# Reordering the loads issued by the sync engine: edge stream, table clearing, constants, z tables and x windows

A Trainium2 kernel in raw Bass, reviewed for correctness before it was run.

## The reference

~~~python
import numpy as np
import jax
import jax.numpy as jnp
def _softmax(x, axis=-1):
    return jax.nn.softmax(x, axis=axis)
def _gelu(x):
    return jax.nn.gelu(x, approximate=True)
def _silu(x):
    return jax.nn.silu(x)
def _sigmoid(x):
    return jax.nn.sigmoid(x)
def _layernorm(x, axis=-1, eps=1e-05):
    m = jnp.mean(x, axis=axis, keepdims=True)
    v = jnp.var(x, axis=axis, keepdims=True)
    return (x - m) / jnp.sqrt(v + eps)
def _scatter_add(tgt, idx, src, axis=0):
    return tgt.at[idx].add(src)
def _segment_sum(src, seg, n):
    return jax.ops.segment_sum(src, seg, n)
kernel_name = 'mk_gnn_preln_d1_gnn_r8_6732b0'
def setup_inputs(seed: int=0):
    np.random.seed(seed)
    _w = jnp.asarray
    def _rec_inputs():
        import jax
        import jax.numpy as jnp
        _gk = jax.random.key(seed)
        x = -0.0003713 + 1 * jax.random.normal(jax.random.fold_in(_gk, 1), (12500, 256), jnp.float32)
        _s = jax.random.randint(jax.random.fold_in(_gk, 2), (100000,), 0, 12500, jnp.int32)
        _d = jax.random.randint(jax.random.fold_in(_gk, 3), (100000,), 0, 12500, jnp.int32)
        _loop = jnp.arange(12500, dtype=jnp.int32)
        src = jnp.concatenate([_s, _d, _loop])
        dst = jnp.concatenate([_d, _s, _loop])
        _o = jnp.argsort(dst, stable=True)
        src = src[_o]
        dst = dst[_o]
        edge_attr_128 = 9.41057e-06 + 1 * jax.random.normal(jax.random.fold_in(_gk, 11), (212500, 128), jnp.float32)
        node_vec1 = jax.random.uniform(jax.random.fold_in(_gk, 13), (12500, 1), jnp.float32, 0.0, 0.999973)
        node_vec1_n2 = jax.random.uniform(jax.random.fold_in(_gk, 14), (12500, 1), jnp.float32, 0.0, 0.999973)
        return (x, src, dst, edge_attr_128, node_vec1, node_vec1_n2)
    x, src, dst, edge_attr_128, node_vec1, node_vec1_n2 = _rec_inputs()
    def _L0_gnn_setup():
        import jax, jax.numpy as jnp
        import numpy as np
        NUM_NODES = 6250
        NUM_EDGES = 200000
        NODE_DIM = 256
        EDGE_DIM = 128
        MAX_IN_DEGREE = 512
        MAX_OUT_DEGREE = 512
        key = jax.random.key(seed)
        ks = jax.random.split(key, 12)
        x = jax.random.normal(ks[0], (NUM_NODES, NODE_DIM), dtype=jnp.float32)
        edge_index = jax.random.randint(ks[1], (2, NUM_EDGES), 0, NUM_NODES, dtype=jnp.int64 if jax.config.read('jax_enable_x64') else jnp.int32)
        edge_attr = jax.random.normal(ks[2], (NUM_EDGES, EDGE_DIM), dtype=jnp.float32)
        voronoi_values = jax.random.uniform(ks[3], (NUM_NODES, 1), dtype=jnp.float32)
        centralities = jax.random.uniform(ks[4], (NUM_NODES, 1), dtype=jnp.float32)
        z_in = jax.random.normal(ks[5], (MAX_IN_DEGREE, NODE_DIM), dtype=jnp.float32)
        z_out = jax.random.normal(ks[6], (MAX_OUT_DEGREE, NODE_DIM), dtype=jnp.float32)
        W_cent = jax.random.normal(ks[7], (1, NODE_DIM), dtype=jnp.float32) * 0.5
        b_cent = jnp.zeros((NODE_DIM,), dtype=jnp.float32)
        W_vor = jax.random.normal(ks[8], (1, NODE_DIM), dtype=jnp.float32) * 0.5
        b_vor = jnp.zeros((NODE_DIM,), dtype=jnp.float32)
        W_sum = jax.random.normal(ks[9], (EDGE_DIM, NODE_DIM), dtype=jnp.float32) * (1.0 / np.sqrt(EDGE_DIM))
        b_sum = jnp.zeros((NODE_DIM,), dtype=jnp.float32)
        return {'x': x, 'edge_index': edge_index, 'edge_attr': edge_attr, 'voronoi_values': voronoi_values, 'centralities': centralities, 'z_in': z_in, 'z_out': z_out, 'W_cent': W_cent, 'b_cent': b_cent, 'W_vor': W_vor, 'b_vor': b_vor, 'W_sum': W_sum, 'b_sum': b_sum}
    _L0_gnn_all = _L0_gnn_setup()
    _L0_gnn_in = {k: v for k, v in _L0_gnn_all.items() if k in ('z_in', 'z_out', 'W_cent', 'b_cent', 'W_vor', 'b_vor', 'W_sum', 'b_sum')}
    del _L0_gnn_all
    return {'x': x, 'src': src, 'dst': dst, 'edge_attr_128': edge_attr_128, 'node_vec1': node_vec1, 'node_vec1_n2': node_vec1_n2, 'L0_gnn_z_in': _L0_gnn_in['z_in'], 'L0_gnn_z_out': _L0_gnn_in['z_out'], 'L0_gnn_W_cent': _L0_gnn_in['W_cent'], 'L0_gnn_b_cent': _L0_gnn_in['b_cent'], 'L0_gnn_W_vor': _L0_gnn_in['W_vor'], 'L0_gnn_b_vor': _L0_gnn_in['b_vor'], 'L0_gnn_W_sum': _L0_gnn_in['W_sum'], 'L0_gnn_b_sum': _L0_gnn_in['b_sum']}
def reference(x, src, dst, edge_attr_128, node_vec1, node_vec1_n2, L0_gnn_z_in, L0_gnn_z_out, L0_gnn_W_cent, L0_gnn_b_cent, L0_gnn_W_vor, L0_gnn_b_vor, L0_gnn_W_sum, L0_gnn_b_sum):
    import jax
    import jax.numpy as jnp
    def _L0_gnn_ref(x, edge_index, edge_attr, voronoi_values, centralities, z_in, z_out, W_cent, b_cent, W_vor, b_vor, W_sum, b_sum):
        import jax, jax.numpy as jnp
        import numpy as np
        NUM_NODES = 6250
        NUM_EDGES = 200000
        NODE_DIM = 256
        EDGE_DIM = 128
        MAX_IN_DEGREE = 512
        MAX_OUT_DEGREE = 512
        num_nodes = x.shape[0]
        src = edge_index[0]
        dst = edge_index[1]
        ones = jnp.ones_like(src, dtype=jnp.int32)
        in_deg = jnp.minimum(jax.ops.segment_sum(ones, dst, num_segments=num_nodes), MAX_IN_DEGREE - 1)
        out_deg = jnp.minimum(jax.ops.segment_sum(ones, src, num_segments=num_nodes), MAX_OUT_DEGREE - 1)
        edge_proj = edge_attr @ W_sum + b_sum
        sum3d = jax.ops.segment_sum(edge_proj, src, num_segments=num_nodes)
        cent_term = jax.nn.sigmoid(centralities @ W_cent + b_cent)
        vor_term = jax.nn.sigmoid(voronoi_values @ W_vor + b_vor)
        return x + z_in[in_deg] + z_out[out_deg] + cent_term + vor_term + sum3d
    edge_index = jnp.stack([src, dst])
    h = jnp.maximum(_layernorm(x, axis=-1), 0.0)
    x = x + _L0_gnn_ref(h, edge_index, edge_attr_128, node_vec1, node_vec1_n2, L0_gnn_z_in, L0_gnn_z_out, L0_gnn_W_cent, L0_gnn_b_cent, L0_gnn_W_vor, L0_gnn_b_vor, L0_gnn_W_sum, L0_gnn_b_sum)
    return x
_drawn_inputs = setup_inputs
def setup_inputs(seed=0):
    import zlib
    import numpy as np
    out = dict(_drawn_inputs(seed))
    spreads = {'L0_gnn_b_cent': (0.0, 2.0), 'L0_gnn_b_vor': (0.0, 2.0), 'L0_gnn_b_sum': (0.0, 0.1)}
    factors = {'node_vec1': 8.0, 'node_vec1_n2': 8.0, 'L0_gnn_W_cent': 4.116, 'L0_gnn_W_vor': 4.361}
    for name, (base, spread) in spreads.items():
        noise = np.random.default_rng([zlib.crc32(name.encode()), seed]).standard_normal(out[name].shape)
        drawn = base * np.exp(spread * noise) if base else spread * noise
        out[name] = jnp.asarray(drawn.astype(out[name].dtype))
    for name, factor in factors.items():
        out[name] = (out[name] * factor).astype(out[name].dtype)
    return out
~~~

## The kernel before

This version passed the check below.

~~~python
from contextlib import ExitStack
import concourse.bass as bass
from concourse import mybir
ALU = mybir.AluOpType
ACT = mybir.ActivationFunctionType
F32 = mybir.dt.float32
BF16 = mybir.dt.bfloat16
I32 = mybir.dt.int32
P = 128
TABLES = 5
QUAD = 4
LOAD_TILES = 10
EDGE_SLOTS = 4
SUM_SLOTS = 4
NODE_P = 125
WIDE_P = 112
TAIL_WINDOWS = 7
X_WINDOWS = 10
GROUP = 32
EPS = 1e-5
def gnn_kernel(nc, x, src, dst, edge, cent, vor, z_in, z_out, w_cent, b_cent, w_vor, b_vor, w_sum, b_sum,
               tables, out):
    N, D = x.shape
    E, F = edge.shape
    DEG = z_in.shape[0]
    KZ = DEG // P
    FULL = E // P
    REST = E - FULL * P
    NT = FULL + (REST > 0)
    NQ = -(-NT // QUAD)
    NW = N // NODE_P
    ROWS = tables[0].shape[0]
    assert N == NW * NODE_P and NODE_P <= P and NW <= P and ROWS == NW * P >= N + P and F == P
    assert REST > 0 and FULL % LOAD_TILES == 0 and DEG % P == 0
    assert NW % X_WINDOWS == 0
    NTP = NQ * QUAD
    NLOAD = FULL // LOAD_TILES
    ZERO_COPIES = 8
    ZERO_COLS = NW * F // ZERO_COPIES
    tail_sizes = [2]
    while sum(tail_sizes) < NW:
        left = NW - sum(tail_sizes)
        tail_sizes.append(min(TAIL_WINDOWS, left - 2) if left > 2 else left)
    tail_start = [sum(tail_sizes[:c]) for c in range(len(tail_sizes) + 1)]
    NTAIL = len(tail_sizes)
    table_of = [0] * 4 + [0, 1] * 4 + [0, 1, 2] * 4 + [0, 1, 2, 3] * 4
    table_of += [i % TABLES for i in range(NT - len(table_of))]
    turn = [table_of[:i].count(t) for i, t in enumerate(table_of)]
    def tiles(q):
        return range(min(QUAD, NT - q * QUAD))
    side = [[] for _ in range(NQ)]
    HIST_SLOTS = NQ // 2
    for h in range(NQ):
        side[h // 2].append(("hist", h))
    for w in range(NW):
        side[HIST_SLOTS - NW + w].append(("stats", w))
    side[HIST_SLOTS].append(("degrees", 0))
    for w in range(NW + 1):
        side[HIST_SLOTS + 1 + 2 * w].append(("node", w))
    assert not side[NQ - 1]
    with ExitStack() as ctx:
        def sb(name, shape, dt=F32):
            return ctx.enter_context(nc.sbuf_tensor(name, shape, dt))
        def sem(name):
            return ctx.enter_context(nc.semaphore(name))
        base = sb("base", [P, NW, D])
        edge_ring = sb("edge_ring", [P, EDGE_SLOTS * LOAD_TILES * F])
        edge_last = sb("edge_last", [P, F])
        summed = sb("summed", [P, SUM_SLOTS, QUAD * F])
        same = sb("same", [P, 2, QUAD * P])
        index_area = sb("index_area", [P, 4 * NTP])
        src_i = index_area[:, 0:NT].bitcast(I32)
        key_f = index_area[:, NTP:2 * NTP]
        halves = index_area[:, 2 * NTP:4 * NTP].bitcast(BF16).rearrange("p (k t) -> p k t", k=4)
        scratch = sb("scratch", [P, 5 * 512])
        dst_i = scratch[:, 0:NT].bitcast(I32)
        z_f = scratch[:, 0:2 * KZ * D]
        pre = scratch[:, 0:1024].rearrange("p (b n) -> p b n", b=2)
        gate = scratch[:, 1024:2048].rearrange("p (b n) -> p b n", b=2)
        normed = scratch[:, 2048:2560].rearrange("p (b n) -> p b n", b=2)
        z_parts = sb("z_parts", [P, 3, 2 * KZ * D], BF16)
        zeros = z_parts[:, :, :].rearrange("p a b -> p (a b)").bitcast(F32)[:, 0:ZERO_COLS]
        hot_hi = sb("hot_hi", [P, 2, P, 2, QUAD], BF16)
        hot_lo = sb("hot_lo", [P, 2, NW, 2, QUAD], BF16)
        z_hot = sb("z_hot", [P, 2, 2, KZ, NODE_P], BF16)
        ident = sb("ident", [P, P])
        ident_b = sb("ident_b", [P, P], BF16)
        weigh_bits = sb("weigh_bits", [P, P // GROUP], I32)
        look_bits = sb("look_bits", [P, P // GROUP], I32)
        weigh, look = weigh_bits[:, :].bitcast(F32), look_bits[:, :].bitcast(F32)
        seen = sb("seen", [P, 2, QUAD, P // GROUP])
        iota_hi = sb("iota_hi", [P, P, 2, QUAD], BF16)
        iota_lo = sb("iota_lo", [P, NW, 2, QUAD], BF16)
        dummy_i = sb("dummy_i", [P, 1], I32)
        dummy = sb("dummy_row", [P, 1])
        bins = sb("bins", [P, KZ])
        earlier = sb("earlier", [P, 2, QUAD])
        divert = sb("divert", [P, 2, QUAD])
        vec_cols = sb("vec_cols", [P, 2, NW])
        rows_b = sb("rows_b", [P, 5, D])
        w_sb = sb("w_sb", [P, D])
        stats = sb("stats", [P, 2, 6])
        meanvar = sb("meanvar", [P, NW, 2])
        rstd = sb("rstd", [P, 3, NW])
        shift = sb("shift", [P, NW])
        outdeg = sb("outdeg", [P, NW])
        degc = sb("degc", [P, 2, NW])
        pair = scratch[:, 0:4 * F].rearrange("p (b n) -> p b n", b=2)
        sumT = scratch[:, 4 * F:6 * F].rearrange("p (b n) -> p b n", b=2)
        tail = [edge_ring[:, 0:TAIL_WINDOWS * TABLES * F], index_area[:, 0:TAIL_WINDOWS * TABLES * F]]
        tail = [t.rearrange("p (w t f) -> p w t f", t=TABLES, f=F) for t in tail]
        bank = [ctx.enter_context(nc.psum_tensor(f"bank{i}", [P, 512], F32)) for i in range(8)]
        ps_src = bank[0:2]
        ps_sum = bank[2:4]
        ps_out_count, ps_in_count = bank[4][:, 0:NW], bank[5][:, 0:NW]
        ps_deg = [bank[6], bank[4]]
        ps_z = [bank[7], bank[5]]
        ps_seen = [b[:, 0:QUAD * (P // GROUP)].rearrange("p (t g) -> p t g", t=QUAD) for b in ps_src]
        ps_sumT = bank[0:2]
        ps_y = bank[2:4]
        s_idx_in = [sem("s_src_in"), sem("s_dst_in")]
        s_const_in = sem("s_const_in")
        s_z_in = sem("s_z_in")
        s_zeroed = [sem(f"s_zeroed{i}") for i in range(2)]
        s_edge = [sem(f"s_edge{i}") for i in range(EDGE_SLOTS)]
        s_edge_last = sem("s_edge_last")
        s_x = [sem(f"s_x{i}") for i in range(NW // X_WINDOWS)]
        s_scatter = [sem(f"s_scatter{t}") for t in range(TABLES)]
        s_tail = [sem(f"s_tail{i}") for i in range(2)]
        s_out = sem("s_out")
        s_made = sem("s_made")
        s_fill = sem("s_fill")
        s_cleared = sem("s_cleared")
        s_keys = sem("s_keys")
        s_chain = sem("s_chain")
        s_srow = sem("s_srow")
        s_same = sem("s_same")
        s_seen = sem("s_seen")
        s_rows = sem("s_rows")
        s_comb = sem("s_comb")
        s_evac = sem("s_evac")
        s_hot = sem("s_hot")
        s_count = sem("s_count")
        s_mean = sem("s_mean")
        s_var = sem("s_var")
        s_root = sem("s_root")
        s_deg = sem("s_deg")
        s_degrow = sem("s_degrow")
        s_zhot = sem("s_zhot")
        s_z = sem("s_z")
        s_pre = sem("s_pre")
        s_norm = sem("s_norm")
        s_gate = sem("s_gate")
        s_node = sem("s_node")
        s_pair = sem("s_pair")
        s_sumT = sem("s_sumT")
        s_sumT_sb = sem("s_sumT_sb")
        s_y = sem("s_y")
        s_fin = sem("s_fin")
        def load_of(w):
            return max(c for c in range(NTAIL) if tail_start[c] <= w)
        def edges_of(g):
            s = g % EDGE_SLOTS
            n = LOAD_TILES * F
            return edge_ring[:, s * n:(s + 1) * n], edge[0:FULL * P, :].rearrange(
                "(p t) f -> p (t f)", p=P)[:, g * n:(g + 1) * n]
        def by_partition(ap):
            return ap.rearrange("(p w) d -> p w d", w=NW)
        def store(act, c):
            w0, w1 = tail_start[c:c + 2]
            act.wait_ge(s_fin, w1)
            for p0, p1 in ((0, WIDE_P), (WIDE_P, NODE_P)):
                act.dma_start(by_partition(out)[p0:p1, w0:w1, :], base[p0:p1, w0:w1, :]).then_inc(s_out, 16)
        block = ctx.enter_context(nc.Block())
        @block.sync
        def _(sp):
            sp.dma_start(src_i[:, 0:FULL], src[0:FULL * P].rearrange("(p t) -> p t", p=P)).then_inc(s_idx_in[0], 16)
            def load(g):
                a, b = edges_of(g)
                sp.dma_start(a, b).then_inc(s_edge[g % EDGE_SLOTS], 16)
            load(0)
            sp.wait_ge(s_cleared, 1)
            pieces = [(t, a) for t in range(TABLES) for a in range(ZERO_COPIES)]
            for n, (t, a) in enumerate(pieces):
                if n >= 2:
                    sp.wait_ge(s_zeroed[n % 2], 16 * (n // 2))
                table = tables[t].rearrange("r f -> (r f)").rearrange("(p a c) -> p a c", p=P, a=ZERO_COPIES)
                sp.dma_start(table[:, a, :], zeros).then_inc(s_zeroed[n % 2], 16)
                if n == 1:
                    sp.dma_start(dst_i[:, 0:FULL], dst[0:FULL * P].rearrange("(p t) -> p t", p=P)).then_inc(s_idx_in[1], 16)
                if n % 8 == 7 and n // 8 + 1 < EDGE_SLOTS:
                    load(n // 8 + 1)
            sp.wait_ge(s_cleared, 4)
            sp.dma_start(edge_last[0:REST, :], edge[FULL * P:E, :]).then_inc(s_edge_last, 16)
            for k, v in enumerate((cent, vor)):
                sp.dma_start(vec_cols[0:NODE_P, k, :], v.rearrange("(p w) o -> p (w o)", w=NW)).then_inc(s_const_in, 16)
            for k, v in enumerate((w_cent, w_vor, b_cent, b_vor, b_sum)):
                row = v if k < 2 else v.rearrange("(o d) -> o d", o=1)
                sp.dma_start(rows_b[:, k, :], row[0].partition_broadcast(P)).then_inc(s_const_in, 16)
            sp.dma_start(w_sb[:, :], w_sum).then_inc(s_const_in, 16)
            sp.wait_ge(s_keys, 2)
            for k, z in enumerate((z_in, z_out)):
                sp.dma_start(z_f[:, k * KZ * D:(k + 1) * KZ * D].rearrange("p (c d) -> p c d", c=KZ),
                             z.rearrange("(c p) d -> p c d", p=P)).then_inc(s_z_in, 16)
            for g in range(EDGE_SLOTS, NLOAD):
                i, r = divmod(g, 4)
                if r == 0 and 0 < i <= len(s_x):
                    i -= 1
                    w0, w1 = i * X_WINDOWS, (i + 1) * X_WINDOWS
                    for p0, p1 in ((0, WIDE_P), (WIDE_P, NODE_P)):
                        sp.dma_start(base[p0:p1, w0:w1, :], by_partition(x)[p0:p1, w0:w1, :]).then_inc(s_x[i], 16)
                sp.wait_ge(s_comb, ((g - EDGE_SLOTS + 1) * LOAD_TILES - 1) // QUAD + 1)
                load(g)
            sp.wait_ge(s_comb, NQ)
            sp.wait_ge(s_rows, NQ)
            sp.wait_ge(s_count, NQ)
            for t in range(TABLES):
                sp.wait_ge(s_scatter[t], 16 * table_of.count(t))
            for c in range(NTAIL):
                w0, w1 = tail_start[c:c + 2]
                if c >= 2:
                    sp.wait_ge(s_sumT, tail_start[c - 1])
                for t in range(TABLES):
                    sp.dma_start(tail[c % 2][:, 0:w1 - w0, t, :], by_partition(tables[t])[:, w0:w1, :]).then_inc(s_tail[c % 2], 16)
            sp.wait_ge(s_out, 16 * 2 * NTAIL)
        @block.gpsimd
        def _(pool):
            g = nc.gpsimd
            g.iota(dummy_i[:, :], pattern=[[0, 1]], base=N, channel_multiplier=1).then_inc(s_made, 1)
            g.memset(ident[:, :], 0.0).then_inc(s_fill, 1)
            g.memset(weigh_bits[:, :], 0).then_inc(s_fill, 1)
            g.memset(look_bits[:, :], 0).then_inc(s_fill, 1)
            pool.wait_ge(s_fill, 3)
            fills = 3
            for a in range(P // GROUP):
                r = slice(a * GROUP, (a + 1) * GROUP)
                for bits, step in ((weigh_bits, -2), (look_bits, 2)):
                    g.iota(bits[r, a:a + 1], pattern=[[0, 1]], base=127 << 23,
                           channel_multiplier=step << 23).then_inc(s_fill, 1)
                    fills += 1
                    pool.wait_ge(s_fill, fills)
            g.affine_select(out=ident[:, :], in_=ident[:, :], compare_op=ALU.not_equal, fill=1.0, base=0,
                            pattern=[[-1, P]], channel_multiplier=1).then_inc(s_made, 1)
            g.iota(iota_hi[:, :, :, :], pattern=[[P, P], [0, 2 * QUAD]], base=0, channel_multiplier=0,
                   allow_small_or_imprecise_dtypes=True).then_inc(s_made, 1)
            g.iota(iota_lo[:, :, :, :], pattern=[[1, NW], [0, 2 * QUAD]], base=0, channel_multiplier=0,
                   allow_small_or_imprecise_dtypes=True).then_inc(s_made, 1)
            g.iota(bins[:, :], pattern=[[P, KZ]], base=0, channel_multiplier=1,
                   allow_small_or_imprecise_dtypes=True).then_inc(s_made, 1)
            for q in range(NQ):
                pool.wait_ge(s_rows, q + 1)
                pool.wait_ge(s_evac, q + 1)
                for i in range(len(tiles(q))):
                    c = q * QUAD + i
                    t = table_of[c]
                    if turn[c] == 0:
                        for half in s_zeroed:
                            pool.wait_ge(half, 16 * (t + 1) * ZERO_COPIES // 2)
                    else:
                        pool.wait_ge(s_scatter[t], 16 * turn[c])
                    g.indirect_dma_start(tables[t][:, :], bass.IndirectOffsetOnAxis(src_i[:, c:c + 1], 0),
                                         summed[:, q % SUM_SLOTS, i * F:(i + 1) * F], None,
                                         compute_op=ALU.add).then_inc(s_scatter[t], 16)
        @block.vector
        def _(dve):
            v = nc.vector
            chained = [0]
            def link(ins):
                chained[0] += 1
                ins.then_inc(s_chain, 1)
                dve.wait_ge(s_chain, chained[0])
            v.memset(zeros, 0.0).then_inc(s_cleared, 1)
            dve.wait_ge(s_made, 1)
            v.tensor_copy(src_i[:, FULL:NT], dummy_i[:, :]).then_inc(s_cleared, 1)
            v.tensor_copy(dst_i[:, FULL:NT], dummy_i[:, :]).then_inc(s_cleared, 1)
            v.memset(edge_last[:, :], 0.0).then_inc(s_cleared, 1)
            v.tensor_copy(dummy[:, :], dummy_i[:, :])
            dve.wait_ge(s_made, 5)
            v.tensor_copy(ident_b[:, :], ident[:, :])
            for a in range(1, P // GROUP):
                link(v.memset(look[a * GROUP:(a + 1) * GROUP, 0:a], 4.0 ** GROUP))
            work = base[:, 0:4 * (NTP // D + 1), :].rearrange("p a b -> p (a b)")
            work_i, quot, rest, over = (work[:, k * NTP:k * NTP + NT] for k in range(4))
            work_i = work_i.bitcast(I32)
            def keys(k):
                whole = (src_i, dst_i)[k]
                dve.wait_ge(s_idx_in[k], 32)
                link(v.tensor_scalar(rest, whole, -(NW - 1) / 2, 1.0 / NW, ALU.add, ALU.mult))
                link(v.tensor_copy(work_i, rest))
                link(v.tensor_copy(quot, work_i))
                link(v.scalar_tensor_tensor(out=rest, in0=quot, scalar=-float(NW), in1=whole,
                                            op0=ALU.mult, op1=ALU.add))
                link(v.tensor_scalar(over, rest, float(NW), None, ALU.is_ge))
                link(v.tensor_tensor(quot, quot, over, ALU.add))
                link(v.scalar_tensor_tensor(out=rest, in0=over, scalar=-float(NW), in1=rest,
                                            op0=ALU.mult, op1=ALU.add))
                if k == 0:
                    link(v.scalar_tensor_tensor(out=key_f[:, 0:NT], in0=quot, scalar=float(P), in1=rest,
                                                op0=ALU.mult, op1=ALU.add))
                v.tensor_copy(halves[:, 2 + k, 0:NT], rest)
                v.tensor_scalar(halves[:, k, 0:NT], quot, float(P), None, ALU.mult).then_inc(s_keys, 1)
                dve.wait_ge(s_keys, k + 1)
            keys(0)
            def mark(ins):
                chained[0] += 1
                ins.then_inc(s_chain, 1)
                return chained[0]
            def need(count):
                dve.wait_ge(s_chain, count)
            def quad(q):
                n = len(tiles(q))
                c = q * QUAD
                dve.wait_ge(s_srow, q + 1)
                if q >= 2:
                    dve.wait_ge(s_comb, q - 1)
                v.tensor_tensor(same[:, q % 2, 0:n * P].rearrange("p (t j) -> p t j", t=n),
                                ps_src[q % 2][:, 0:n * P].rearrange("p (t j) -> p t j", t=n),
                                key_f[:, c:c + n].unsqueeze(2).to_broadcast([P, n, P]),
                                ALU.is_equal).then_inc(s_same, 1)
            def rows(q):
                n, b, c = len(tiles(q)), q % 2, q * QUAD
                dve.wait_ge(s_comb, q + 1)
                v.tensor_tensor(seen[:, b, 0:n, :], ps_seen[b][:, 0:n, :],
                                look.unsqueeze(1).to_broadcast([P, n, P // GROUP]), ALU.mult).then_inc(s_seen, 1)
                yield
                dve.wait_ge(s_seen, q + 1)
                m = mark(v.tensor_reduce(earlier[:, b, 0:n], seen[:, b, 0:n, :], mybir.AxisListType.X, ALU.add))
                yield
                need(m)
                if q >= 2:
                    dve.wait_ge(s_rows, q - 1)
                m = mark(v.tensor_scalar(divert[:, b, 0:n], earlier[:, b, 0:n], 2.0, dummy[:, 0:1],
                                         ALU.is_ge, ALU.mult))
                yield
                need(m)
                v.tensor_tensor(src_i[:, c:c + n], divert[:, b, 0:n], src_i[:, c:c + n],
                                ALU.max).then_inc(s_rows, 1)
            def hist(h):
                if h >= 2:
                    dve.wait_ge(s_count, h - 1)
                n, c = len(tiles(h)), h * QUAD
                for hot, iota, k, bins_ in ((hot_hi, iota_hi, 0, P), (hot_lo, iota_lo, 2, NW)):
                    last = v.tensor_tensor(hot[:, h % 2, :, :, 0:n],
                                           halves[:, k:k + 2, c:c + n].unsqueeze(1).to_broadcast([P, bins_, 2, n]),
                                           iota[:, :, :, 0:n], ALU.is_equal)
                    if k == 0:
                        yield
                last.then_inc(s_hot, 1)
                yield
            def stat(w):
                if w % X_WINDOWS == 0:
                    i = w // X_WINDOWS
                    dve.wait_ge(s_x[i], 32)
                if w >= 2:
                    dve.wait_ge(s_mean, w - 1)
                m = mark(v.bn_stats(stats[0:NODE_P, w % 2, :], base[0:NODE_P, w, :]))
                yield
                need(m)
                v.bn_aggr(meanvar[0:NODE_P, w, :], stats[0:NODE_P, w % 2, :]).then_inc(s_mean, 1)
                yield
                if w == NW - 1:
                    dve.wait_ge(s_mean, NW)
                    v.tensor_scalar(rstd[0:NODE_P, 0, :], meanvar[0:NODE_P, :, 1], EPS, None, ALU.add).then_inc(s_var, 1)
            def z_split():
                dve.wait_ge(s_z_in, 32)
                for half in s_zeroed:
                    dve.wait_ge(half, 16 * TABLES * ZERO_COPIES // 2)
                link(v.tensor_copy(z_parts[:, 0, :], z_f))
                link(v.tensor_tensor(z_f, z_f, z_parts[:, 0, :], ALU.subtract))
                link(v.tensor_copy(z_parts[:, 1, :], z_f))
                link(v.tensor_tensor(z_f, z_f, z_parts[:, 1, :], ALU.subtract))
                link(v.tensor_copy(z_parts[:, 2, :], z_f))
            def degrees():
                z_split()
                dve.wait_ge(s_count, NQ)
                v.tensor_copy(outdeg[:, :], ps_out_count)
                v.tensor_scalar(degc[:, 0, :], ps_in_count, DEG - 1.0, None, ALU.min)
                v.tensor_scalar(degc[:, 1, :], ps_out_count, DEG - 1.0, None, ALU.min)
                dve.wait_ge(s_root, 1)
                link(v.reciprocal(rstd[0:NODE_P, 2, :], rstd[0:NODE_P, 1, :]))
                v.scalar_tensor_tensor(out=shift[0:NODE_P, :], in0=meanvar[0:NODE_P, :, 0], scalar=-1.0,
                                       in1=rstd[0:NODE_P, 2, :], op0=ALU.mult, op1=ALU.mult).then_inc(s_deg, 1)
                dve.wait_ge(s_deg, 1)
                dve.wait_ge(s_const_in, 16 * 8)
            def node_args(w):
                b = w % 2
                if w >= 2:
                    dve.wait_ge(s_gate, w - 1)
                for k in range(2):
                    last = v.scalar_tensor_tensor(out=pre[0:NODE_P, b, k * D:(k + 1) * D], in0=rows_b[0:NODE_P, k, :],
                                                  scalar=vec_cols[0:NODE_P, k, w:w + 1], in1=rows_b[0:NODE_P, 2 + k, :],
                                                  op0=ALU.mult, op1=ALU.add)
                    if k == 0:
                        yield
                last.then_inc(s_pre, 1)
                yield
                dve.wait_ge(s_degrow, w + 1)
                if w >= 2:
                    dve.wait_ge(s_z, w - 1)
                for k in range(2):
                    last = v.tensor_tensor(z_hot[:, b, k, :, :],
                                           ps_deg[b][:, k * P:k * P + NODE_P].unsqueeze(1).to_broadcast([P, KZ, NODE_P]),
                                           bins[:, :].unsqueeze(2).to_broadcast([P, KZ, NODE_P]), ALU.is_equal)
                    if k == 0:
                        yield
                last.then_inc(s_zhot, 1)
                yield
            def node_sum(w):
                b = w % 2
                acc = base[0:NODE_P, w, :]
                dve.wait_ge(s_norm, w + 1)
                m = mark(v.tensor_tensor(acc, acc, normed[0:NODE_P, b, :], ALU.add))
                dve.wait_ge(s_gate, w + 1)
                for part in (gate[0:NODE_P, b, 0:D], gate[0:NODE_P, b, D:2 * D]):
                    yield
                    need(m)
                    m = mark(v.tensor_tensor(acc, acc, part, ALU.add))
                yield
                need(m)
                m = mark(v.scalar_tensor_tensor(out=acc, in0=rows_b[0:NODE_P, 4, :], scalar=outdeg[0:NODE_P, w:w + 1],
                                                in1=acc, op0=ALU.mult, op1=ALU.add))
                yield
                need(m)
                dve.wait_ge(s_z, w + 1)
                v.tensor_tensor(acc, ps_z[b][0:NODE_P, 0:D], acc, ALU.add).then_inc(s_node, 1)
                yield
            def in_turn(*works):
                works = list(works)
                while works:
                    works = [x for x in works if next(x, "done") != "done"]
            def side_work(q):
                for what, i in side[q]:
                    if what == "hist":
                        yield from hist(i)
                    elif what == "stats":
                        yield from stat(i)
                    elif what == "degrees":
                        degrees()
                    else:
                        works = ([node_args(i)] if i < NW else []) + ([node_sum(i - 1)] if i > 0 else [])
                        while works:
                            works = [x for x in works if next(x, "done") != "done"]
                            yield
            quad(0)
            for q in range(NQ):
                if q + 1 < NQ:
                    quad(q + 1)
                if q == 0:
                    keys(1)
                in_turn(rows(q), side_work(q))
            def finish(w):
                dve.wait_ge(s_y, w + 1)
                v.tensor_tensor(base[0:NODE_P, w, :], ps_y[w % 2][0:NODE_P, 0:D], base[0:NODE_P, w, :], ALU.add).then_inc(s_fin, 1)
            dve.wait_ge(s_node, NW)
            for w in range(NW):
                c = load_of(w)
                dve.wait_ge(s_tail[c % 2], 16 * TABLES * (c // 2 + 1))
                if w >= 2:
                    dve.wait_ge(s_sumT, w - 1)
                part = tail[c % 2][:, w - tail_start[c], 0:4, :].rearrange("p t f -> p (t f)")
                v.tensor_tensor(pair[:, w % 2, :], part[:, 0:2 * F], part[:, 2 * F:4 * F], ALU.add).then_inc(s_pair, 1)
                if w >= 2:
                    finish(w - 2)
            finish(NW - 2)
            finish(NW - 1)
        @block.scalar
        def _(act):
            a = nc.scalar
            act.wait_ge(s_cleared, 3)
            for k, (v, to) in enumerate(((src, src_i), (dst, dst_i))):
                act.dma_start(to[0:REST, FULL:NT], v[FULL * P:E].rearrange("(p t) -> p t", t=1)).then_inc(s_idx_in[k], 16)
            for q in range(NQ):
                n = len(tiles(q))
                act.wait_ge(s_comb, q + 1)
                if q >= SUM_SLOTS:
                    for i in range(QUAD):
                        c = (q - SUM_SLOTS) * QUAD + i
                        act.wait_ge(s_scatter[table_of[c]], 16 * (turn[c] + 1))
                a.activation(summed[:, q % SUM_SLOTS, 0:n * F], ps_sum[q % 2][:, 0:n * F], ACT.Copy).then_inc(s_evac, 1)
                for what, i in side[q]:
                    if what == "degrees":
                        act.wait_ge(s_var, 1)
                        a.activation(rstd[0:NODE_P, 1, :], rstd[0:NODE_P, 0, :], ACT.Sqrt).then_inc(s_root, 1)
                    elif what == "node" and i < NW:
                        b = i % 2
                        if i == 0:
                            act.wait_ge(s_deg, 1)
                        if i >= 2:
                            act.wait_ge(s_node, i - 1)
                        a.activation(normed[0:NODE_P, b, :], base[0:NODE_P, i, :], ACT.Relu, bias=shift[0:NODE_P, i:i + 1],
                                     scale=rstd[0:NODE_P, 2, i:i + 1]).then_inc(s_norm, 1)
                        act.wait_ge(s_pre, i + 1)
                        a.activation(gate[0:NODE_P, b, :], pre[0:NODE_P, b, :], ACT.Sigmoid).then_inc(s_gate, 1)
            for w in range(NW):
                act.wait_ge(s_sumT, w + 1)
                if w >= 2:
                    act.wait_ge(s_y, w - 1)
                a.activation(sumT[:, w % 2, :], ps_sumT[w % 2][:, 0:P], ACT.Copy).then_inc(s_sumT_sb, 1)
                c = load_of(w)
                if c > 0 and w == tail_start[c] + 1:
                    store(act, c - 1)
            store(act, NTAIL - 1)
        @block.tensor
        def _(pe):
            t_ = nc.tensor
            def spread(q):
                if q >= 2:
                    pe.wait_ge(s_seen, q - 1)
                for t in tiles(q):
                    c = q * QUAD + t
                    for k, part in enumerate((0, 2)):
                        last = t_.matmul(ps_src[q % 2][:, t * P:(t + 1) * P],
                                         halves[:, part, c:c + 1].to_broadcast([P, P]),
                                         ident_b[:, :], start=(k == 0), stop=(k == 1))
                last.then_inc(s_srow, 1)
            def combine(q):
                pe.wait_ge(s_same, q + 1)
                if q >= 2:
                    pe.wait_ge(s_evac, q - 1)
                for t in tiles(q):
                    c = q * QUAD + t
                    if c < FULL:
                        g = c // LOAD_TILES
                        if t == 0 or c % LOAD_TILES == 0:
                            pe.wait_ge(s_edge[g % EDGE_SLOTS], 16 * (g // EDGE_SLOTS + 1))
                        at = (g % EDGE_SLOTS) * LOAD_TILES + c % LOAD_TILES
                        row = edge_ring[:, at * F:(at + 1) * F]
                    else:
                        pe.wait_ge(s_edge_last, 16)
                        row = edge_last[:, :]
                    t_.matmul(ps_sum[q % 2][:, t * F:(t + 1) * F], same[:, q % 2, t * P:(t + 1) * P], row,
                              start=True, stop=True)
                    last = t_.matmul(ps_seen[q % 2][:, t, :], same[:, q % 2, t * P:(t + 1) * P], weigh,
                                     start=True, stop=True)
                last.then_inc(s_comb, 1)
            def count(h):
                pe.wait_ge(s_hot, h + 1)
                for t in tiles(h):
                    for k, acc in enumerate((ps_out_count, ps_in_count)):
                        c = h * QUAD + t
                        last = t_.matmul(acc, hot_hi[:, h % 2, :, k, t], hot_lo[:, h % 2, :, k, t],
                                         start=(c == 0), stop=(c == NT - 1))
                last.then_inc(s_count, 1)
            def spread_degrees(w):
                if w >= 2:
                    pe.wait_ge(s_zhot, w - 1)
                for k in range(2):
                    last = t_.matmul(ps_deg[w % 2][:, k * P:k * P + NODE_P], degc[:, k, w:w + 1].to_broadcast([P, P]),
                                     ident[:, 0:NODE_P], start=True, stop=True)
                last.then_inc(s_degrow, 1)
            def pick_z(w):
                pe.wait_ge(s_zhot, w + 1)
                if w >= 2:
                    pe.wait_ge(s_node, w - 1)
                b, n = w % 2, 0
                for k in range(2):
                    for c in range(KZ):
                        for part in range(3):
                            at = (k * KZ + c) * D
                            last = t_.matmul(ps_z[b][0:NODE_P, 0:D], z_hot[:, b, k, c, :], z_parts[:, part, at:at + D],
                                             start=(n == 0), stop=(n == 6 * KZ - 1))
                            n += 1
                last.then_inc(s_z, 1)
            pe.wait_ge(s_keys, 1)
            pe.wait_ge(s_made, 5)
            spread(0)
            spread(1)
            for q in range(NQ):
                combine(q)
                for what, i in side[q - 1] if q > 0 else ():
                    if what == "hist":
                        count(i)
                    elif what == "degrees":
                        pe.wait_ge(s_deg, 1)
                        spread_degrees(0)
                    elif what == "node" and i < NW:
                        if i + 1 < NW:
                            spread_degrees(i + 1)
                        pick_z(i)
                if q + 2 < NQ:
                    spread(q + 2)
            def transpose_sum(w):
                pe.wait_ge(s_pair, w + 1)
                if w >= 2:
                    pe.wait_ge(s_sumT_sb, w - 1)
                c = load_of(w)
                parts = [pair[:, w % 2, 0:F], pair[:, w % 2, F:2 * F]]
                parts += [tail[c % 2][:, w - tail_start[c], t, :] for t in range(4, TABLES)]
                for k, part in enumerate(parts):
                    last = t_.matmul(ps_sumT[w % 2][:, 0:P], part, ident[:, :],
                                     start=(k == 0), stop=(k == len(parts) - 1))
                last.then_inc(s_sumT, 1)
            def project(w):
                pe.wait_ge(s_sumT_sb, w + 1)
                if w >= 2:
                    pe.wait_ge(s_fin, w - 1)
                t_.matmul(ps_y[w % 2][0:NODE_P, 0:D], sumT[:, w % 2, 0:NODE_P], w_sb[:, :], start=True, stop=True).then_inc(s_y, 1)
            transpose_sum(0)
            for w in range(NW):
                if w + 1 < NW:
                    transpose_sum(w + 1)
                project(w)
_INS = ['x', 'src', 'dst', 'edge_attr_128', 'node_vec1', 'node_vec1_n2', 'L0_gnn_z_in', 'L0_gnn_z_out',
        'L0_gnn_W_cent', 'L0_gnn_b_cent', 'L0_gnn_W_vor', 'L0_gnn_b_vor', 'L0_gnn_W_sum', 'L0_gnn_b_sum']
def kernel(**inputs):
    import numpy as _np
    import concourse.bacc as _bacc
    from concourse import mybir as _mybir
    from concourse.bass_utils import run_bass_kernel_spmd as _run
    nc = _bacc.Bacc("TRN2", target_bir_lowering=False, num_devices=1)
    arrays, aps = {}, {}
    for name in _INS:
        a = _np.ascontiguousarray(inputs[name])
        arrays[f"in_{name}_dram"] = a
        aps[name] = nc.dram_tensor(f"in_{name}_dram", a.shape, _mybir.dt.from_np(a.dtype), kind="ExternalInput").ap()
    n, d = inputs['x'].shape
    f = inputs['edge_attr_128'].shape[1]
    out = nc.dram_tensor("out_0_dram", (n, d), _mybir.dt.float32, kind="ExternalOutput").ap()
    tables = [nc.dram_tensor(f"table{t}", (n // NODE_P * P, f), _mybir.dt.float32).ap() for t in range(TABLES)]
    gnn_kernel(nc, aps['x'], aps['src'], aps['dst'], aps['edge_attr_128'], aps['node_vec1_n2'], aps['node_vec1'],
               aps['L0_gnn_z_in'], aps['L0_gnn_z_out'], aps['L0_gnn_W_cent'], aps['L0_gnn_b_cent'],
               aps['L0_gnn_W_vor'], aps['L0_gnn_b_vor'], aps['L0_gnn_W_sum'], aps['L0_gnn_b_sum'], tables, out)
    r = _run(nc, [arrays], core_ids=[0])
    return r.results[0]["out_0_dram"]
~~~

## The change

The edge stream should run ahead without a pause, so each cleared scatter table is now followed by one edge load through a helper that waits for its ring slot. Transfers that are needed only much later, namely the z tables, the constants with the last edge tile, and the ten groups of x windows, move into a list. One entry of the list is issued after every fourth edge load, so that the early queue carries only what the pipeline needs at once.

~~~diff
--- before.py
+++ after.py
@@ -1,5 +1,6 @@
 from contextlib import ExitStack
+from functools import partial
 import concourse.bass as bass
 from concourse import mybir
 ALU = mybir.AluOpType
 ACT = mybir.ActivationFunctionType
@@ -177,8 +178,12 @@
             sp.dma_start(src_i[:, 0:FULL], src[0:FULL * P].rearrange("(p t) -> p t", p=P)).then_inc(s_idx_in[0], 16)
             def load(g):
                 a, b = edges_of(g)
                 sp.dma_start(a, b).then_inc(s_edge[g % EDGE_SLOTS], 16)
+            def feed(g):
+                if g >= EDGE_SLOTS:
+                    sp.wait_ge(s_comb, ((g - EDGE_SLOTS + 1) * LOAD_TILES - 1) // QUAD + 1)
+                load(g)
             load(0)
             sp.wait_ge(s_cleared, 1)
             pieces = [(t, a) for t in range(TABLES) for a in range(ZERO_COPIES)]
             for n, (t, a) in enumerate(pieces):
@@ -187,31 +192,34 @@
                 table = tables[t].rearrange("r f -> (r f)").rearrange("(p a c) -> p a c", p=P, a=ZERO_COPIES)
                 sp.dma_start(table[:, a, :], zeros).then_inc(s_zeroed[n % 2], 16)
                 if n == 1:
                     sp.dma_start(dst_i[:, 0:FULL], dst[0:FULL * P].rearrange("(p t) -> p t", p=P)).then_inc(s_idx_in[1], 16)
-                if n % 8 == 7 and n // 8 + 1 < EDGE_SLOTS:
-                    load(n // 8 + 1)
-            sp.wait_ge(s_cleared, 4)
-            sp.dma_start(edge_last[0:REST, :], edge[FULL * P:E, :]).then_inc(s_edge_last, 16)
-            for k, v in enumerate((cent, vor)):
-                sp.dma_start(vec_cols[0:NODE_P, k, :], v.rearrange("(p w) o -> p (w o)", w=NW)).then_inc(s_const_in, 16)
-            for k, v in enumerate((w_cent, w_vor, b_cent, b_vor, b_sum)):
-                row = v if k < 2 else v.rearrange("(o d) -> o d", o=1)
-                sp.dma_start(rows_b[:, k, :], row[0].partition_broadcast(P)).then_inc(s_const_in, 16)
-            sp.dma_start(w_sb[:, :], w_sum).then_inc(s_const_in, 16)
-            sp.wait_ge(s_keys, 2)
-            for k, z in enumerate((z_in, z_out)):
-                sp.dma_start(z_f[:, k * KZ * D:(k + 1) * KZ * D].rearrange("p (c d) -> p c d", c=KZ),
-                             z.rearrange("(c p) d -> p c d", p=P)).then_inc(s_z_in, 16)
-            for g in range(EDGE_SLOTS, NLOAD):
-                i, r = divmod(g, 4)
-                if r == 0 and 0 < i <= len(s_x):
-                    i -= 1
-                    w0, w1 = i * X_WINDOWS, (i + 1) * X_WINDOWS
-                    for p0, p1 in ((0, WIDE_P), (WIDE_P, NODE_P)):
-                        sp.dma_start(base[p0:p1, w0:w1, :], by_partition(x)[p0:p1, w0:w1, :]).then_inc(s_x[i], 16)
-                sp.wait_ge(s_comb, ((g - EDGE_SLOTS + 1) * LOAD_TILES - 1) // QUAD + 1)
-                load(g)
+                if a == ZERO_COPIES - 1:
+                    feed(t + 1)
+            def constants():
+                sp.wait_ge(s_cleared, 4)
+                sp.dma_start(edge_last[0:REST, :], edge[FULL * P:E, :]).then_inc(s_edge_last, 16)
+                for k, v in enumerate((cent, vor)):
+                    sp.dma_start(vec_cols[0:NODE_P, k, :], v.rearrange("(p w) o -> p (w o)", w=NW)).then_inc(s_const_in, 16)
+                for k, v in enumerate((w_cent, w_vor, b_cent, b_vor, b_sum)):
+                    row = v if k < 2 else v.rearrange("(o d) -> o d", o=1)
+                    sp.dma_start(rows_b[:, k, :], row[0].partition_broadcast(P)).then_inc(s_const_in, 16)
+                sp.dma_start(w_sb[:, :], w_sum).then_inc(s_const_in, 16)
+            def z_tables():
+                sp.wait_ge(s_keys, 2)
+                for k, z in enumerate((z_in, z_out)):
+                    sp.dma_start(z_f[:, k * KZ * D:(k + 1) * KZ * D].rearrange("p (c d) -> p c d", c=KZ),
+                                 z.rearrange("(c p) d -> p c d", p=P)).then_inc(s_z_in, 16)
+            def x_windows(i):
+                sp.wait_ge(s_keys, 2)
+                w0, w1 = i * X_WINDOWS, (i + 1) * X_WINDOWS
+                for p0, p1 in ((0, WIDE_P), (WIDE_P, NODE_P)):
+                    sp.dma_start(base[p0:p1, w0:w1, :], by_partition(x)[p0:p1, w0:w1, :]).then_inc(s_x[i], 16)
+            later = [z_tables, constants] + [partial(x_windows, i) for i in range(len(s_x))]
+            for g in range(TABLES + 1, NLOAD):
+                feed(g)
+                if g % 4 == 0 and later:
+                    later.pop(0)()
             sp.wait_ge(s_comb, NQ)
             sp.wait_ge(s_rows, NQ)
             sp.wait_ge(s_count, NQ)
             for t in range(TABLES):
~~~

## The check

The check is the build for the chip, then a run in the instruction-level simulator with its race detector on. The run must end, and the outputs must be finite and agree with the reference within bounds. The ways it can end:

A. it passes
B. a data race: two accesses to the same memory (SBUF, PSUM or DRAM) that nothing orders, a PSUM bank conflict among them
C. a semaphore race: a wait that different increments can meet, or an increment or clear that is not ordered with a wait and can change what the wait sees
D. deadlock or hang: instructions wait on each other for ever, whether the build finds the cycle, the simulator stops, or the run times out
E. NaN or inf turns up in an output or on the way
F. wrong values: finite, but they differ from the reference by more than the check allows
G. a read of memory that was never written or still holds another tile's data, or an access out of bounds
H. the build refuses the kernel: no space, an operand or instruction that the hardware rules do not allow, or a check of the builder such as low-precision accumulation
I. the chip stops the program with an error

## The review, before the run

Sizes: NT = 1661, FULL = 1660, NQ = 416, NW = 100, NLOAD = 166, ten `s_x` semaphores. Only the sync engine's program changes. The risks are a wait placed ahead of work that its own condition needs, a load that is lost, and a deadline missed by a later transfer.

**Least trusted: waits inside the clearing loop.** `feed(t + 1)` runs for t = 0..4, so loads 4 and 5 now sit in that loop with a wait on `s_comb`.
- `feed(4)` waits for (10-1)//4+1 = 3 and holds back the clearing of table 4. `feed(5)` waits for 19//4+1 = 5, after all 40 pieces have been issued.
- Combines 0..4 cover tiles 0..19, which need edge loads 0 and 1 only. Both are issued earlier.
- `combine(4)` needs `s_evac` >= 3. ACT waits for scatters only from `q >= SUM_SLOTS`, so evacuations 0..3 need no table.
- `quad(4)` needs `spread(4)`, hence `s_seen` >= 3. That comes from `rows(2)`, which waits on PE and DVE only.
- `keys(1)` needs the dst load issued at n == 1 and ACT's remainder load. Both come before `feed(4)`.
- `hist` at trip q needs counts up to 2q, which PE issues after `combine(q)`. No sync transfer is involved.
- Table 4 is first used at tile 44 (quad 11), and table 3 at tile 27. Tables 0..3 are issued before `feed(4)`.

No cycle is found. `feed(6)` wants `s_comb` >= 8. `combine(7)` needs evacuation 5, hence the scatters of quad 1 into tables 0 and 1, which are cleared.

**Edge ring.** `load(0)`, `feed(1..5)` and `range(TABLES + 1, NLOAD)` give loads 0..165 once each. The formula for slot reuse is unchanged. Load 4 overwrites tiles 0..9, last read by combine 2, and 3 is the required count. Load 5 overwrites tiles 10..19, last read by combine 4, and 5 is the required count. PE has waited for the previous full 16 on each `s_edge`, so one transfer per semaphore is in flight. This agrees with the Trainium skill's page on DMA, which asks for one semaphore per slot in flight.

**Deferred list.** Twelve entries are popped at g = 8, 12, ..., 52, and the loop reaches 164, so none is left over.
- `z_tables` at g = 8: it writes `scratch` over `dst_i`. `sp.wait_ge(s_keys, 2)` orders it after the DVE reads and, through DVE, after the fill of `dst_i` and ACT's remainder load. It no longer follows the `s_cleared` >= 4 wait, but the DVE program order behind `s_keys` covers that. It is used at slot 208.
- `constants` at g = 12: `s_cleared` >= 4 still guards `edge_last`. The eight increments match `16 * 8`. They are used at slot 208, and `edge_last` at quad 415.
- `x_windows(i)` at g = 16+4i: the wait before it is 129//4+1+10i = 33+10i combines. `stat(10i)` runs at slot 108+10i, so it is always about 75 quads ahead. The last group is issued at count 123 and needed at slot 198.
- DVE's `work` covers `base` windows 0..27, which x groups 0, 1 and 2 overwrite. `x_windows` repeats the `s_keys` >= 2 wait, so both key passes are over.
- Each `s_x[i]` receives two increments of 16, and `stat` waits for 32.

**Clearing.** The two-deep `s_zeroed` chain is unchanged, and its counts of 320 per half still match `z_split`, so `z_parts` cannot overwrite `zeros` while it is being read. Pool's waits per table still match 16*(t+1)*4.

**Final use of constants.** `project` reads `w_sb` without its own wait. DVE waits on `s_const_in` in `degrees` before any `s_pair`, and PE waits on `s_pair`. This holds as before.

**Python.** `partial` is imported and binds `i` at construction, so the ten entries differ. Shapes, dtypes and arithmetic are unchanged, and no PSUM bank is touched.

Chances: A 93%, B 2%, C 1%, D 2%, E 0.3%, F 0.7%, G 0.5%, H 0.4%, I 0.1%.
Forecast: A

## The result

The version passed the check.

## Which parts matter

Each of these was run through the same check:

- the change without its part at lines 191 to 213 (from `if n % 8 == 7 and n // 8 + 1 < EDGE_SLOTS:`) of the kernel before: passed the check

## Why

The change alters only the sync engine's program: the order of its transfers and waits, with an `s_keys` wait added before each group of x windows. It holds because every wait that moved can still be met, and every moved transfer still arrives before its user.

**Waits inside the clearing loop.** In code order, `feed(4)` sits after the 32 pieces of tables 0 to 3 and before the 8 pieces of table 4. It waits for `s_comb` >= (10-1)//4+1 = 3. Combines 0 to 2 need edge loads 0 and 1 and no scatter, because ACT waits for scatters only under `if q >= SUM_SLOTS:`. `feed(5)` follows all 40 pieces and waits for 19//4+1 = 5, which is met the same way. Table 4 is first used at tile 44, in quad 11.

The room here is finite. Tile 40, in quad 10, reads load 4, so a wait of 11 or more before `load(4)` could not be met. Had `feed` lost its `EDGE_SLOTS` term, `feed(4)` would have asked for 49//4+1 = 13. Sync would stop before `load(4)`, PE would stop in `combine(10)` for that load, and neither could go on (not run).

**Ring slots.** Load 4 overwrites tiles 0 to 9, which combine 2 reads last. Load 5 overwrites tiles 10 to 19, which combine 4 reads last. The waits of 3 and 5 are exactly those counts. A bare `load(t + 1)` in the loop would have let load 4 write slot 0 while PE could still be reading it (not run).

**Each load once.** `load(0)`, `feed(1)` to `feed(5)` and `range(TABLES + 1, NLOAD)` give 0 to 165. With the old start `EDGE_SLOTS`, loads 4 and 5 would have been issued twice, and later counts on those two `s_edge` semaphores would no longer have marked the intended load (not run).

**Deferred transfers.** The twelve entries leave the list at g = 8 to 52. `x_windows(i)` is issued once `s_comb` reaches 33+10i, and DVE asks for it in slot 108+10i, so the margin is 75 quads. The step of 4 matters. With `g % 8`, group i would be issued at 53+20i. For group 6, sync would wait for 173 ahead of `x_windows(6)`. DVE would stop in slot 168 at `dve.wait_ge(s_x[i], 32)`, having issued `quad(169)`, so `s_comb` could reach at most 170. That is a deadlock (not run). The z tables and constants are issued after counts of 13 and 23 and are needed in slot 208.

**Aliased memory.** The z tables overwrite `dst_i`, and x groups 0 to 2 overwrite the key workspace in `base`. `sp.wait_ge(s_keys, 2)` orders both. It is also implied at those points: `quad(2)` follows `keys(1)` in DVE order, so any `s_comb` >= 3 means that the keys are done. Losing that wait alone should therefore not break this version (not run).

**What the runs settle.** The whole change passed. The run without lines 191 to 213 keeps only the import and an unused helper, so it issues the same instructions as the kernel before, and its pass was to be expected. No run removes a single wait or shifts a single load, so which waits are needed rests on counting. No timing is shown, so whether the edge stream runs faster is open.

## On a chip

The Trainium skill's page on DMA says that transfers issued from one engine need not finish in order, and that two transfers in flight on one semaphore can meet a wait early. The code stays within this: `s_edge` and `s_zeroed` have one transfer in flight each, and the waits on `s_x` and `s_const_in` ask for the full total. No chip run is shown, so the new order and its speed are unproved there.

## The review in hindsight

The forecast of A was right. The step that decided it was to put numbers on the waits that moved into the clearing loop: 3 and 5 for `feed(4)` and `feed(5)`, set against what combines 0 to 4 need, including that "evacuations 0..3 need no table". That closed the only place where sync could wait on work needing a piece it had not yet issued.

The second deciding step was the deadline for the x windows, "33+10i" against slot "108+10i" for all ten groups, not for the first alone. The alias of `dst_i` with the z tables, and of `base` with the key workspace, was also tied to a line.

No real flaw shows. The review could have added that the `s_comb` counts already imply the finished keys, which makes the repeated `s_keys` wait spare.

## What to carry to other kernels

When a wait moves ahead of other work in one engine's program, list what the awaited count needs and check that none of it stands later in that same program. When transfers are deferred onto a periodic schedule, compute issue count and need count for the last entry as well as the first, since the two can grow at different rates. When a loop's first trips move elsewhere, count every index once and recheck the reuse wait for those trips. A pass with the whole changed part left out says little about any single wait inside it.
